# A change to a kernel

A Trainium2 kernel in raw Bass. Each change is traced through the code before it is run; then its result is given, and at the end why.

## The inputs

From the reference program:

~~~python
kernel_name = 'mk_seq_postln_d2_jaxref_r2_342a64'
~~~

The reference program's inputs, by name, type and shape:

~~~text
L0_attn_x: float32 [8, 1024, 512]
L0_attn_Wq: float32 [512, 128]
L0_attn_bq: float32 [128]
L0_attn_Wk: float32 [512, 128]
L0_attn_bk: float32 [128]
L0_attn_Wv: float32 [512, 128]
L0_attn_bv: float32 [128]
L0_attn_Wa: float32 [512, 1]
L0_attn_ba: float32 [1]
L0_attn_Wb: float32 [512, 1]
L0_attn_bb: float32 [1]
L0_attn_Wg: float32 [512, 128]
L0_attn_bg: float32 [128]
L0_attn_Wo: float32 [128, 512]
L0_attn_bo: float32 [512]
L0_ffn_qweights: int32 [6, 512, 512]
L0_ffn_scales: float32 [6, 512, 32]
L0_ffn_biases: float32 [6, 512]
L0_ffn_lora_a: float32 [6, 32, 512]
L0_ffn_lora_b: float32 [6, 512, 32]
L0_ffn_ln_gamma: float32 [3, 512]
L0_ffn_ln_beta: float32 [3, 512]
L1_attn_Wq: float32 [512, 512]
L1_attn_Wkv: float32 [512, 128]
L1_attn_Wk: float32 [128, 512]
L1_attn_Wv: float32 [128, 0]
L1_attn_Wo: float32 [512, 512]
L1_attn_q_g: float32 [32]
L1_attn_k_g: float32 [32]
L1_ffn_U1: float32 [512, 128]
L1_ffn_V1: float32 [128, 2048]
L1_ffn_b1: float32 [2048]
L1_ffn_U2: float32 [2048, 128]
L1_ffn_V2: float32 [128, 512]
L1_ffn_b2: float32 [512]
~~~

## The kernel

This version passes the check below. Parts that the changes do not touch are left out, as marked.

~~~python
import math
from contextlib import ExitStack
import concourse.bass as bass
from concourse import mybir
F32 = mybir.dt.float32
F32R = mybir.dt.float32r
I32 = mybir.dt.int32
U8 = mybir.dt.uint8
ALU = mybir.AluOpType
ACT = mybir.ActivationFunctionType
P = 128
LN_EPS = 1e-5
LO_ROW = 32
def wait(eng, sem, value):
    if isinstance(value, int) and value <= 0:
        return
    eng.wait_ge(sem, value)
# ... lines 18 to 41 left out
        batches, _, dim = shape
# ... lines 43 to 50 left out
        at = self.small_at = self.base + self.LAYERS * layer
# ... lines 52 to 65 left out
def delta_rule_and_weights(nc, x, w, consts, masks, x1, q, kept):
# ... lines 67 to 69 left out
    GB = 4
    GROUPS = batches // GB
    CHUNKS = steps // P
    LEVELS = P.bit_length() - 1
# ... lines 74 to 83 left out
    with nc.cleanup_on_exit(), ExitStack() as ctx:
        at_of = {}
        def lay(at, entries, limit=None):
# ... lines 87 to 98 left out
        gate, khat, bv, DT, A, qkA, qkT, XZ, S, x_in, x_res = ([None] * GROUPS for _ in range(11))
# ... lines 100 to 104 left out
        qkT[0], XZ[0], S[0] = lay(W_at[1], [("qkT0", [P, GB, 3, P], F32), ("XZ0", four_slots, F32), ("S0", [P, GB, 2, P], F32)], W_at[2])
# ... lines 106 to 113 left out
        mask, wo_st, sq = lay(kept.b_all_at, [("mask", [P, LEVELS, P], I32), ("wo_st", [P, dim], F32), ("sq", [P, P], F32)], kept.x_in_at)
# ... lines 115 to 121 left out
            ("wU", wide_tile, F32), ("PT", wide_tile, F32), ("og", wide_tile, F32), ("ogT_hi", wide_tile, F32R), ("ogT_lo", wide_tile, F32R),
# ... lines 123 to 129 left out
        ident = ident4[:, 0, :]
# ... lines 131 to 149 left out
        pair = [p[:, :].rearrange("p (s z n) -> p s z n", s=2, z=2) for p in p_pair]
        pair4 = [p[:, :].rearrange("p (s n) -> p s n", s=GB) for p in p_pair]
# ... lines 152 to 175 left out
        p_ab_parts = p_tr[0][0:LO_ROW + 2, :].rearrange("p (s n) -> p s n", s=GB)
        p_a0 = p_tr[1][:, 0:GB]
        p_ab = p_tr[0][:, 0:2 * GB].rearrange("p (s z) -> p s z", z=2)
        names = """consts_in mask_in w_ident w_in b_in bo_in res_done w_hi_done w_lo_done w_ab_zero w_ab_done ab_low_done ab_sum_done bank_written seeded filled
# ... lines 180 to 186 stand in the diff
            dequant_done rows_used wT_ps W_hi_done W_lo_done""".split()
        w_ = {n: sem(f"weights_{n}") for n in prep_names}
        q_in = [sem(f"weights_q_in{l}") for l in range(QLAYERS)]
        x_in_dma = [sem(f"x_in_dma{g}") for g in range(GROUPS)]
        x_res_dma = [sem(f"x_res_dma{g}") for g in range(GROUPS)]
        block = ctx.enter_context(nc.Block())
        STATES = GB * GROUPS * (CHUNKS - 1)
        def state_used(c):
            return not isinstance(c, int) or c < CHUNKS - 1
        def rows(dram, c, g):
            return dram[g * GB:(g + 1) * GB, bass.ds(c * P, P), :].rearrange("b p d -> p b d")
        def order(text):
            pieces = []
            for word in text.split():
                what, *i = word.rstrip("'").split(".")
                i = tuple(int(v) for v in i)
                pieces.append((what, i if len(i) > 1 else i[0], word.count("'")))
# ... lines 204 to 210 stand in the diff
            Y.3.0 T.3.0 Y.3.1 T.3.1 X.3.0 X.3.1
            Y.4.0 T.4.0 Y.4.1 T.4.1 X.4.0 X.4.1
            Y.5.0 T.5.0 Y.5.1 T.5.1 X.5.0 X.5.1
            Y.6.0 T.6.0 Y.6.1 T.6.1 inverse.0 z.2' inverse.1 z.3'""")
# ... lines 215 to 221 left out
        ORDER_PREVIOUS = with_more({
            ("norm", 1, 2): [("unit", 0, 0)] + dequants((0, 0)),
            ("norm", 3, 2): dequants((0, 1)),
            ("kh", 0, 0): dequants((0, 2), (0, 3))})
        ORDER_LAST = with_more({
            ("norm", 1, 2): dequants((1, 0)),
            ("norm", 3, 2): dequants((1, 1)),
            ("kh", 0, 0): dequants((1, 2), (1, 3)),
            ("kh", 1, 0): [("bv", 0, 0)],
            ("X", (1, 1), 0): dequants((2, 0)),
            ("X", (2, 0), 0): [("stats", 0, 1), ("la_hi", 0, 0), ("la_lo", 0, 0)],
            ("X", (2, 1), 0): dequants((2, 1)),
            ("X", (3, 0), 0): [("norm", 0, 1), ("la_hi", 1, 0)],
            ("X", (3, 1), 0): [("stats", 1, 1), ("la_lo", 1, 0), ("lb_hi", 0, 0), ("lb_hi", 1, 0)],
            ("X", (4, 0), 0): dequants((2, 2)) + [("lb_hi", 2, 0), ("lb_lo", 0, 0)],
            ("X", (4, 1), 0): [("norm", 1, 1), ("la_hi", 2, 0), ("la_lo", 2, 0)],
            ("X", (5, 0), 0): dequants((2, 3)) + [("la_hi", 3, 0), ("la_lo", 3, 0)],
            ("X", (5, 1), 0): dequants((3, 0)),
            ("inverse", 0, 0): [("KS", 0, 0)]})
        def tail(text):
            units = ((CHUNKS - 1, 1), (CHUNKS - 1, 0))
# ... lines 243 to 255 left out
        RING = [piece[:2] for piece in TAIL if piece[0] in ("lbT", "tile")]
        EARLY_PIECES = len([piece for piece in TAIL[:TAIL.index(("ogT", 0, (CHUNKS - 1, 1)))] if piece[0] in ("lbT", "tile")])
# ... lines 258 to 272 left out
        def ring_free(eng, *piece):
            n = RING.index(piece)
            bank = RING_BANK[n]
            if not ring_read(eng, bank, n):
                if bank is p_wide:
                    eng.wait_ge(s_["PT_done"], GROUPS * CHUNKS)
                elif bank is p_pair[0]:
                    eng.wait_ge(s_["inverse_done"], 2 * GROUPS * CHUNKS)
                elif bank is not p_tr[0] and bank is not p_tr[1]:
                    eng.wait_ge(s_["z_done"], GB * (GROUPS * CHUNKS - 1))
        def run(eng, pieces):
            def preparation(*rounds, order=ORDER):
                for what, i, behind in order:
                    if what in pieces and behind < len(rounds):
                        pieces[what](*rounds[behind], i)
            preparation((0, 0))
            preparation((0, 1), (0, 0))
            with eng.Fori(1, CHUNKS - 1) as c:
                preparation((c, 0), (c - 1, 1), (c - 1, 0))
                preparation((c, 1), (c, 0), (c - 1, 1))
            preparation((CHUNKS - 1, 0), (CHUNKS - 2, 1), (CHUNKS - 2, 0), order=ORDER_PREVIOUS)
            preparation((CHUNKS - 1, 1), (CHUNKS - 1, 0), (CHUNKS - 2, 1), order=ORDER_LAST)
            for what, i, unit in TAIL:
                if what in pieces:
                    pieces[what](*unit, i)
        @block.sync
        def _(sp):
# ... lines 300 to 311 left out
            def store(c, g):
                wait(sp, s_["x1_done"], GB * (GROUPS * c + g + 1))
                sp.dma_start(rows(x1, c, g), z[:, :, :]).then_inc(s_["x1_out"], 16)
            def load(c, g):
                wait(sp, s_["xT_ps"], GB * (GROUPS * c + g - 1))
# ... lines 317 to 336 left out
            sp.wait_ge(s_["xT_ps"], GB * (GROUPS * CHUNKS - 1))
# ... lines 338 to 340 left out
            sp.wait_ge(s_["xT_ps"], GB * GROUPS * CHUNKS)
# ... lines 342 to 344 left out
            sp.wait_ge(s_["proj_ps"], GB * GROUPS * CHUNKS)
            load_rows(3)
            load_la(la_st_early, slice(0, EARLY), "la_early_in")
            sp.wait_ge(s_["qkT_ps"], GB * GROUPS * CHUNKS)
            sp.wait_ge(s_["kbv_done"], 5 * GROUPS * CHUNKS)
            sp.dma_start(lb[:, :, :], q["lora_b"].rearrange("l (k p) r -> p (l k) r", p=P)).then_inc(w_["lb_in"], 16)
            store(CHUNKS - 1, 0)
            sp.wait_ge(s_["inverse_ps"], 2 * GROUPS * CHUNKS)
            for i, l in enumerate(kept.BIAS_LAYERS):
                sp.dma_start(kept.b_all[:, i, :], q["biases"][l:l + 1, :].to_broadcast([P, dim])).then_inc(w_["b_all_in"], 16)
            sp.wait_ge(s_["PT_ps"], GROUPS * CHUNKS)
# ... lines 356 to 358 left out
            sp.wait_ge(s_["og_done"], GROUPS * CHUNKS)
# ... lines 360 to 368 left out
            sp.wait_ge(s_["x1_out"], 16 * GROUPS * CHUNKS)
        @block.gpsimd
        def _(pool):
# ... lines 372 to 385 left out
            def root(c, g, h):
# ... lines 387 to 390 left out
            def identity(c, g, h):
                n = GROUPS * c + g
                if h == 0:
                    if not isinstance(n, int) or n > 1:
# ... lines 395 to 397 left out
            def kh(c, g, h):
                n = GROUPS * c + g
                half = slice(2 * h, 2 * h + 2)
                pool.wait_ge(s_["rn_done"], 4 * n + 2 * h + 1)
                pool.wait_ge(s_["ab_done"], n + 1)
                nc.gpsimd.tensor_tensor(rnb[:, half], rn[:, half], ab[:, half, 1], ALU.mult).then_inc(s_["rn_done"], 1)
            def qkA_(c, g, _):
# ... lines 405 to 410 stand in the diff
            def stats_(c, g, s):
                done = GB * (GROUPS * c + g) + s + 1
                pool.wait_ge(s_["mv_done"], done)
                nc.gpsimd.tensor_tensor(veps[:, s:s + 1], mv[:, s, 1:2], eps[:, s:s + 1], ALU.add).then_inc(s_["veps_done"], 1)
                pool.wait_ge(s_["veps_done"], done)
                nc.gpsimd.tensor_tensor(rstd[:, s:s + 1], veps[:, s:s + 1], minus_half[:, s:s + 1], ALU.pow).then_inc(s_["rstd_done"], 1)
            def residual(s):
                def piece(c, g, _):
                    if s == 0:
                        pool.wait_ge(x_res_dma[g], 16 * c + 16)
# ... lines 421 to 426 stand in the diff
            def la_lo(c, g, l):
                pool.wait_ge(w_["la_hi_done"], l + 1)
# ... lines 429 to 439 stand in the diff
                act.dma_start(w_st[:, :, j * P:(j + 1) * P], w[name].rearrange("(k p) c -> p k c", p=P)).then_inc(s_["w_in"], 16)
            for j, name in enumerate(("Wa", "Wb")):
                act.dma_start(w_st[:, :, PROJ + j:PROJ + j + 1], w[name].rearrange("(k p) c -> p k c", p=P), allow_slow_non_contiguous=True).then_inc(s_["w_in"], 16)
            act.dma_start(wo_st[:, :], w["Wo"]).then_inc(s_["w_in"], 16)
# ... lines 444 to 452 left out
            nc.scalar.activation(w_hi[:, :, :], w_st[:, :, :], ACT.Copy).then_inc(s_["w_hi_done"], 1)
            nc.scalar.activation(wo_hi[:, :], wo_st[:, :], ACT.Copy).then_inc(s_["w_hi_done"], 1)
            act.wait_ge(s_["b_in"], B_IN)
            act.wait_ge(s_["bank_written"], 2)
            def seed(c, g, s):
                n = GROUPS * c + g
                if s < 2:
                    wait(act, s_["z_done"], GB * (n - 1) - 1 + s)
                else:
                    act.wait_ge(s_["proj_done"], GB * n + s - 1)
                nc.scalar.activation(p_pj[s % 2][:, :], b_all[:, :], ACT.Copy).then_inc(s_["seeded"], 1)
            def xT(c, g, s):
                act.wait_ge(s_["xT_ps"], GB * (GROUPS * c + g) + s + 1)
                nc.scalar.activation(xT_hi[:, s, :, :], tr4[s % 2], ACT.Copy).then_inc(s_["xT_hi_done"], 1)
                seed(c, g, s)
            def square(c, g, s):
                n = GROUPS * c + g
                act.wait_ge(s_["proj_ps"], GB * n + s + 1)
                wait(act, s_["sq_done"], GB * n + s)
                nc.scalar.activation(sq[:, :], p_pj[s % 2][:, P:2 * P], ACT.Square,
                                     accum_out=ss[:, s:s + 1]).then_inc(s_["sq_done"], 1)
            def copy_(c, g, s):
                nc.scalar.activation(qkv[:, s, :], p_pj[s % 2][:, 0:3 * P], ACT.Copy)
                nc.scalar.activation(gate[g][:, s, :], p_pj[s % 2][:, 3 * P:4 * P], ACT.Sigmoid).then_inc(s_["proj_done"], 1)
            def ab_(c, g, _):
                act.wait_ge(s_["ab_ps"], GROUPS * c + g + 1)
                nc.scalar.activation(ab_low[:, :, :], p_ab_parts[LO_ROW:, :, :], ACT.Copy).then_inc(s_["ab_low_done"], 1)
# ... lines 480 to 482 left out
            def decay(c, g, _):
                act.wait_ge(s_["abT_ps"], GROUPS * c + g + 1)
                nc.scalar.activation(ab[:, :, :], p_ab, ACT.Copy).then_inc(s_["ab_done"], 1)
            def U(c, g, _):
                act.wait_ge(s_["UT_ps"], GROUPS * c + g + 1)
                nc.scalar.activation(UT[:, :, :], pair4[1], ACT.Copy).then_inc(s_["UT_done"], 1)
            def qkT_(c, g, s):
                act.wait_ge(s_["qkT_ps"], GB * (GROUPS * c + g) + s + 1)
                nc.scalar.activation(qkT[g][:, s, :, :], p_tr[s % 2][:, 0:3 * P].rearrange("p (j n) -> p j n", j=3),
                                     ACT.Copy).then_inc(s_["qkT_done"], 1)
# ... lines 493 to 498 stand in the diff
                if i < LEVELS - 1:
                    nc.scalar.activation(in_two(Z_both[:, h, :], i), T_ps_of(h, i), ACT.Copy).then_inc(s_["Z_done"], 1)
                else:
                    nc.scalar.activation(state(g, h)[:, Z_B:Z_A + 1, :], kk_halves[h], ACT.Copy).then_inc(s_["Z_done"], 1)
            def lb_hi(c, g, i):
                act.wait_ge(w_["lb_in"], 16)
                part = slice(2 * KT * i, 2 * KT * (i + 1))
                nc.scalar.activation(lb3[:, part, 0:2, :], lb[:, part, :].unsqueeze(2).to_broadcast([P, 2 * KT, 2, RANK]), ACT.Copy).then_inc(w_["lb_hi_done"], 1)
            def la_hi(c, g, l):
                act.wait_ge(w_["la_early_in" if l < EARLY else "la_late_in"], 48)
                nc.scalar.activation(of_layer(la_early, la_late, l), of_layer(la_st_early, la_st_late, l), ACT.Copy).then_inc(w_["la_hi_done"], 1)
            def lbT_(c, g, l):
                act.wait_ge(w_["lbT_ps"], l + 1)
                nc.scalar.activation(of_layer(lbT_early, lbT_late, l), ring_bank("lbT", l)[0:STACK, :], ACT.Copy).then_inc(w_["lbT_done"], 1)
            def tile(c, g, i):
# ... lines 514 to 520 stand in the diff
            dve.wait_ge(s_["w_hi_done"], 2)
            nc.vector.tensor_tensor(w_lo[:, :, :], w_st[:, :, 0:PROJ], as_f32(w_hi[:, :, 0:PROJ]), ALU.subtract).then_inc(s_["w_lo_done"], 1)
            dve.wait_ge(s_["w_ab_zero"], 1)
            nc.vector.tensor_copy(w_ab[:, :, 0:2], w_st[:, :, PROJ:]).then_inc(s_["w_ab_done"], 1)
            nc.vector.tensor_tensor(w_ab[:, :, LO_ROW:], w_st[:, :, PROJ:], as_f32(w_hi[:, :, PROJ:]), ALU.subtract).then_inc(s_["w_ab_done"], 1)
            nc.vector.tensor_tensor(wo_lo[:, :], wo_st[:, :], as_f32(wo_hi[:, :]), ALU.subtract).then_inc(s_["w_lo_done"], 1)
            settled = (s_["filled"], FILLED)
            dve.wait_ge(*settled)
            def xT(c, g, s):
                dve.wait_ge(s_["xT_hi_done"], GB * (GROUPS * c + g) + s + 1)
                nc.vector.tensor_tensor(xT_lo[:, s, :, :], tr4[s % 2], as_f32(xT_hi[:, s, :, :]),
                                        ALU.subtract).then_inc(s_["xT_lo_done"], 1)
            def ab_(c, g, _):
                if isinstance(c, int) and (c, g) == (0, 0):
# ... lines 535 to 538 left out
            def root(c, g, h):
# ... lines 540 to 543 left out
            def decay(c, g, _):
# ... lines 545 to 547 left out
                nc.vector.tensor_tensor_scan(DT[g][:, :, :].rearrange("p s n -> p (s n)"), p_wide[:, :],
                                             ident4[:, :, :].rearrange("p s n -> p (s n)"), 0.0, ALU.mult, ALU.add).then_inc(s_["scan_done"], 1)
            def kh(c, g, h):
# ... lines 551 to 555 left out
                nc.vector.tensor_tensor(kb[:, half, :], k, rnb[:, half].unsqueeze(2).to_broadcast([P, 2, P]), ALU.mult).then_inc(s_["kbv_done"], 1)
                nc.vector.tensor_tensor(khat[g][:, half, :], k, rn[:, half].unsqueeze(2).to_broadcast([P, 2, P]), ALU.mult).then_inc(s_["kbv_done"], 1)
            def A_(c, g, _):
                n = GROUPS * c + g
                dve.wait_ge(s_["a_first_done"], n + 1)
                nc.vector.tensor_tensor_scan(A[g][:, :, :].rearrange("p s n -> p (s n)"), p_wide[:, :],
                                             a_first[:, :, :].rearrange("p s n -> p (s n)"), 0.0, ALU.mult, ALU.add).then_inc(s_["scan_done"], 1)
            def bv_(c, g, _):
                nc.vector.tensor_tensor(bv[g][:, :, :], qkv[:, :, 2 * P:3 * P], ab[:, :, 1:2].to_broadcast([P, GB, P]), ALU.mult).then_inc(s_["kbv_done"], 1)
            def MnT_(c, g, h):
# ... lines 566 to 568 left out
                if isinstance(c, int) and (c, g, h) == (0, 0, 0):
# ... lines 570 to 572 left out
                    nc.vector.tensor_tensor(mask_both[:, 4:, :], mask_f32[:, 4:, :], pair4[1][:, 0:LEVELS - 4, :], ALU.add).then_inc(s_["mask_done"], 1)
# ... lines 574 to 576 left out
                nc.vector.scalar_tensor_tensor(MnT[:, two, :], kk_halves[h], -1.0, DT[g][:, two, :], ALU.mult, ALU.mult).then_inc(s_["MnT_done"], 1)
            mask_bits = mask_both[:, :, :].bitcast(I32)
            def X0(c, g, h):
# ... lines 580 to 586 left out
                nc.vector.copy_predicated(every_second(state(g, h)[:, X_A, :], 0), every_second(mask_bits[:, 0, :], 0),
                                          every_second(Y_ps_of[h], 0)).then_inc(s_["W0_done"], 1)
# ... lines 589 to 603 left out
            def KS(c, g, _):
# ... lines 605 to 607 left out
                nc.vector.tensor_tensor(bR[:, :, :], bv[g][:, :, :], wide, ALU.subtract).then_inc(s_["bR_done"], 1)
            def U(c, g, _):
                if not state_used(c):
                    return
                dve.wait_ge(s_["U_ps"], GROUPS * c + g + 1)
                nc.vector.tensor_tensor(wU[:, :, :], pair4[0], DT[g][:, :, P - 1:P].to_broadcast([P, GB, P]), ALU.mult).then_inc(s_["wU_done"], 1)
            def PT_(c, g, _):
                dve.wait_ge(s_["PT_ps"], GROUPS * c + g + 1)
                nc.vector.tensor_tensor(PT[:, :, :], wide, DT[g][:, :, :], ALU.mult).then_inc(s_["PT_done"], 1)
            def O(c, g, _):
                n = GROUPS * c + g
                dve.wait_ge(s_["O_ps"], n + 1)
# ... lines 620 to 626 stand in the diff
                nc.vector.tensor_tensor(ogT_lo[:, :, :], small, as_f32(ogT_hi[:, :, :]), ALU.subtract).then_inc(s_["ogT_lo_done"], 1)
            def z_(c, g, s):
                n = GROUPS * c + g
                if s == 0:
                    dve.wait_ge(s_["res_done"], GB * n + GB)
                    wait(dve, s_["x1_out"], 16 * n)
                dve.wait_ge(s_["attn_ps"], GB * n + s + 1)
                nc.vector.tensor_tensor(z[:, s, :], p_pj[s % 2][:, :], x_res[g][:, s, :], ALU.add).then_inc(s_["z_done"], 1)
            def stats_(c, g, s):
                n = GROUPS * c + g
                dve.wait_ge(s_["z_done"], GB * n + s + 1)
                nc.vector.bn_stats(stats[:, s, :], z[:, s, :]).then_inc(s_["stats_done"], 1)
# ... lines 639 to 644 stand in the diff
                nc.vector.tensor_scalar(z[:, s, :], z[:, s, :], mv[:, s, 0:1], rstd[:, s:s + 1],
                                        ALU.subtract, ALU.mult).then_inc(s_["x1_done"], 1)
            def unit_(c, g, _):
                dve.wait_ge(w_["scale_in"], 16)
                nc.vector.tensor_scalar(scale[:, :, :, :], scale[:, :, :, :], 1.0 / QUANT_STEP, None, ALU.mult).then_inc(w_["unit_done"], 1)
                dve.wait_ge(w_["unit_done"], 1)
            def dequant(c, g, i):
# ... lines 652 to 654 left out
                nc.vector.scalar_tensor_tensor(tile, tile.bitcast(I32), QUANT_STEP, scale[:, l, k, :].unsqueeze(2).to_broadcast([P, QGROUPS, dim // QGROUPS]),
                                               ALU.subtract, ALU.mult).then_inc(w_["dequant_done"], 1)
            def low(c, g, i):
                l, j = i
                dve.wait_ge(w_["W_hi_done"], KT * l + j + 1)
                nc.vector.tensor_tensor(kept.W_lo[l][:, j, :], ring_bank("tile", i)[:, :], as_f32(kept.W_hi[l][:, j, :]), ALU.subtract).then_inc(w_["W_lo_done"], 1)
            run(dve, {"xT": xT, "ab": ab_, "root": root, "decay": decay, "kh": kh, "A": A_, "bv": bv_, "MnT": MnT_, "W0": X0, "Y": Y, "X": X, "inverse": inverse, "KS": KS, "U": U, "PT": PT_, "O": O,
                      "ogT": ogT, "z": z_, "stats": stats_, "norm": norm, "unit": unit_, "dequant": dequant, "low": low})
        @block.tensor
        def _(pe):
# ... lines 665 to 667 left out
            for i in range(2):
                mm(p_pj[i][:, :], ident, ident4[:, :, :].rearrange("p s n -> p (s n)"), start=True, stop=True).then_inc(s_["bank_written"], 1)
            def xT(c, g, s):
# ... lines 671 to 675 left out
                for k in range(KT):
                    last = nc.tensor.transpose(tr4[s % 2][:, k, :], x_in[g][:, s, k * P:(k + 1) * P], ident)
                last.then_inc(s_["xT_ps"], 1)
            def proj(c, g, s):
# ... lines 680 to 692 left out
            def ab_(c, g, _):
# ... lines 694 to 701 left out
            def decay(c, g, _):
# ... lines 703 to 712 left out
            def qkT_(c, g, s):
                n = GROUPS * c + g
                if isinstance(c, int) and (c, g, s) == (0, 0, 0):
                    pe.wait_ge(s_["mask_f32_done"], 1)
                    for i in range(LEVELS):
                        last = nc.tensor.transpose(pair4[i // 4][:, i % 4, :], mask_f32[:, i, :], ident)
# ... lines 719 to 727 left out
                for j, src in enumerate((qkv[:, s, 0:P], kb[:, s, :], khat[g][:, s, :])):
                    last = nc.tensor.transpose(p_tr[s % 2][:, j * P:(j + 1) * P], src, ident)
                last.then_inc(s_["qkT_ps"], 1)
            def kk(c, g, h):
                n = GROUPS * c + g
                pe.wait_ge(s_["qkT_done"], GB * n + 2 * h + 2)
                for s in (2 * h, 2 * h + 1):
                    last = mm(kk_halves[h][:, s % 2, :], qkT[g][:, s, 2, :], qkT[g][:, s, 1, :], start=True, stop=True)
                last.then_inc(s_["kk_ps"], 1)
            def M(c, g, h):
                n = GROUPS * c + g
                pe.wait_ge(s_["MnT_done"], 2 * n + h + 1)
                if h == 0:
                    pe.wait_ge(s_["scan_done"], 2 * n + 2)
# ... lines 742 to 747 stand in the diff
                nc.tensor.transpose(X_ps_of[h], MnT[:, 2 * h + 1, :], ident).then_inc(s_["M_ps"], 1)
            def x_made(n, i, h):
                if i == 1:
                    pe.wait_ge(s_["W0_done"], 2 * n + h + 1)
                else:
                    pe.wait_ge(s_["X_done"], 2 * ((LEVELS - 2) * n + i - 2) + h + 1)
            def T(c, g, at):
                i, h = at
                x_made(GROUPS * c + g, i, h)
                nc.tensor.transpose(kk_halves[h][:, 0, :], state(g, h)[:, X_B, :], ident)
                nc.tensor.transpose(kk_halves[h][:, 1, :], state(g, h)[:, X_A, :], ident).then_inc(s_["Z_ps"], 1)
# ... lines 759 to 773 left out
                e = 2 * ((LEVELS - 1) * (GROUPS * c + g) + i - 1) + h + 1
                pe.wait_ge(s_["Z_done"], e)
                pe.wait_ge(s_["L_done"], e)
                mm(last_ps_of[h][:, 0, :], state(g, h)[:, Z_B, :], L[i][:, h, P // 2:], start=True, stop=True)
                mm(last_ps_of[h][:, 1, :], L[i][:, h, :], state(g, h)[:, Z_A, P // 2:], start=True, stop=True).then_inc(s_["inverse_ps"], 1)
# ... lines 779 to 785 stand in the diff
            def U(c, g, _):
                n = GROUPS * c + g
                pe.wait_ge(s_["inverse_done"], 2 * n + 2)
                pe.wait_ge(s_["bR_done"], n + 1)
                for s in range(GB):
                    last = mm(pair4[1][:, s, :], bR[:, s, :], inverse_T(g, s), start=True, stop=True)
                last.then_inc(s_["UT_ps"], 1)
                if not state_used(c):
                    return
                for s in range(GB):
                    last = mm(pair4[0][:, s, :], inverse_T(g, s), bR[:, s, :], start=True, stop=True)
                last.then_inc(s_["U_ps"], 1)
            def PT_(c, g, _):
                pe.wait_ge(s_["UT_done"], GROUPS * c + g + 1)
                for s in range(GB):
                    last = mm(wide[:, s, :], UT[:, s, :], qkT[g][:, s, 0, :], start=True, stop=True)
                last.then_inc(s_["PT_ps"], 1)
            def O(c, g, _):
# ... lines 804 to 807 left out
                for s in range(GB):
                    last = mm(small[:, s, :], PT[:, s, :], khat[g][:, s, :], start=False, stop=s == GB - 1, skip_group_check=True)
                last.then_inc(s_["O_ps"], 1)
            def S_(c, g, _):
                if not state_used(c):
                    return
# ... lines 814 to 823 stand in the diff
                    last = nc.tensor.transpose(small[:, s, :], og[:, s, :], ident)
                last.then_inc(s_["ogT_ps"], 1)
            def attn(c, g, s):
                n = GROUPS * c + g
                pe.wait_ge(s_["ogT_lo_done"], n + 1)
                if s >= 2:
                    pe.wait_ge(s_["z_done"], GB * n + s - 1)
                elif not isinstance(n, int) or n < GROUPS * CHUNKS - 1:
# ... lines 832 to 837 left out
                mm(out, ogT_lo[:, s, :], wo_hi[:, :], start=False, stop=True).then_inc(s_["attn_ps"], 1)
            def lbT_(c, g, l):
                if l == 0:
                    pe.wait_ge(w_["lb_lo_done"], 1)
                ring_free(pe, "lbT", l)
                for k in range(KT):
                    last = nc.tensor.transpose(ring_bank("lbT", l)[0:STACK, k * P:(k + 1) * P], as_f32(lb3[:, KT * l + k, :, :]).rearrange("p c r -> p (c r)"), ident)
                last.then_inc(w_["lbT_ps"], 1)
            def tile(c, g, i):
# ... lines 847 to 851 left out
                for k in range(KT):
                    last = mm(out[:, k * P:(k + 1) * P], rows_of[l % 4][:, k, j * P:(j + 1) * P], ident, start=k == 0, stop=False, is_transpose=True, skip_group_check=True)
# ... lines 854 to 859 left out
                   skip_group_check=True).then_inc(w_["wT_ps"], 1)
            def whole_banks(c, g, _):
                pe.wait_ge(s_["UT_done"], GROUPS * c + g + 1)
                pe.wait_ge(s_["ogT_lo_done"], GROUPS * c + g + 1)
# ... lines 864 to 870 stand in the diff
    LAYERS = kept.LAYERS
    BLOCKS = LAYERS // 2
    R = kept.R
    RT = R // P
# ... lines 875 to 877 left out
    with nc.cleanup_on_exit(), ExitStack() as ctx:
        at = [kept.free_at]
# ... lines 880 to 888 left out
        ident = kept.ident4[:, 0, :]
# ... lines 890 to 902 left out
        mv = per_stream("mv", [P, RT, 2])
        var = per_stream("var", [P, RT])
        rstd = per_stream("rstd", [P, RT])
# ... lines 906 to 908 left out
        S = [{n: sem(f"{n}_{m}") for n in names} for m in range(STREAMS)]
# ... lines 910 to 955 left out
        def run(eng, stages, order, closing):
            for what, m, b, i, behind in order:
                if not behind and what in stages:
                    stages[what](0, m, b, i)
            with eng.Fori(1, STEPS) as t:
                for what, m, b, i, behind in order:
                    if what in stages:
                        stages[what](t - behind, m, b, i)
            for word in closing.split():
                what, _, i = word.partition(".")
                i = int(i or 0)
                if what == "leave":
                    stages[what](STEPS - 1, 1, LAST, i)
                else:
                    stages[what](i)
# ... lines 971 to 973 left out
        def lin_free(eng, t, *piece):
# ... lines 975 to 980 left out
            wait(eng, S[m][signal], count)
# ... lines 982 to 1031 left out
        def _(pool):
            nc.gpsimd.memset(minus_half[:, :], -0.5).then_inc(filled, 1)
            mlp["fill"]()
            def scale_of(t, m, b, r, factor, add):
# ... lines 1036 to 1038 left out
                wait_apart(pool, s["mv_done"], n, (filled, 1))
                nc.gpsimd.tensor_scalar(var[m][:, c], v, factor, add, ALU.mult, ALU.add).then_inc(s["var_done"], 1)
                pool.wait_ge(s["var_done"], n)
                nc.gpsimd.tensor_tensor(rstd[m][:, c], var[m][:, c], minus_half[:, c], ALU.pow).then_inc(s["rstd_done"], 1)
# ... lines 1043 to 1049 left out
        def _(act):
            def enter(t, m, b, k):
                s = S[m]
                act.wait_ge(s["xT_ps"], KT * t + k + 1)
                nc.scalar.activation(h_hi[m][:, k, :], tr[k][:, :], ACT.Copy).then_inc(s["h_hi_done"], 1)
            def turn(t, m, b, k):
                s = S[m]
                n = KT * (BLOCKS * t + b) + k
                act.wait_ge(s["yT_ps"], n + 1)
                nc.scalar.activation(g_hi[m][:, k, :], tr[k][:, :], ACT.Gelu, bias=beta[:, b, k:k + 1], scale=gamma[:, b, k:k + 1])
                nc.scalar.activation(tr[k][:, :], tr[k][:, :], ACT.Gelu, bias=beta[:, b, k:k + 1], scale=gamma[:, b, k:k + 1]).then_inc(s["gelu_done"], 1)
            def down(t, m, b, k):
# ... lines 1062 to 1066 left out
                nc.scalar.activation(h_hi[m][:, k, :], h(m, k), ACT.Copy).then_inc(s["h_hi_done"], 1)
            def seed(t, m, b, r):
                lin_free(act, t, "up", m, b, r)
                nc.scalar.activation(lin_of["up", m, b, r][:, :], b_all[:, BIAS_LAYERS.index(2 * b), :], ACT.Copy).then_inc(S[m]["seeded"], 1)
# ... lines 1071 to 1080 left out
        def _(dve):
            dve.wait_ge(filled, 1)
            def split_h(t, m, at, k, src):
                s = S[m]
                dve.wait_ge(s["h_hi_done"], KT * (BLOCKS * t + at) + k + 1)
                nc.vector.tensor_tensor(h_lo[m][:, k, :], src, as_f32(h_hi[m][:, k, :]), ALU.subtract).then_inc(s["h_lo_done"], 1)
            def enter(t, m, b, k):
                split_h(t, m, 0, k, tr[k][:, :])
            def row_stats(t, m, b, r, src):
                s = S[m]
                n = RT * ((BLOCKS + 1) * t + b) + r
                nc.vector.bn_stats(stats[m][:, r, :], src).then_inc(s["stats_done"], 1)
                wait_apart(dve, s["stats_done"], n + 1, (filled, 1))
                nc.vector.bn_aggr(mv[m][:, r, :], stats[m][:, r, :]).then_inc(s["mv_done"], 1)
            def up(t, m, b, r):
# ... lines 1096 to 1098 left out
                if b == 0 and r == 0:
                    wait(dve, s["x_out"], 16 * t)
                for e in ([r - 1] if r else []) + ([r] if r == RT - 1 else []):
                    n = RT * ((BLOCKS + 1) * t + b) + e + 1
                    dve.wait_ge(s["mv_done"], n)
                    dve.wait_ge(s["rstd_done"], n)
                    nc.vector.tensor_scalar(y[m][:, e, :], lin_of["up", m, b, e][:, :], mv[m][:, e, 0:1], rstd[m][:, e:e + 1],
                                            ALU.subtract, ALU.mult).then_inc(s["lin_read"], 1)
            def turn(t, m, b, k):
                s = S[m]
                n = KT * (BLOCKS * t + b) + k + 1
                dve.wait_ge(s["gelu_done"], n)
                nc.vector.tensor_tensor(g_lo[m][:, k, :], tr[k][:, :], as_f32(g_hi[m][:, k, :]), ALU.subtract).then_inc(s["g_lo_done"], 1)
# ... lines 1112 to 1124 left out
            def leave(t, m, b, r):
# ... lines 1126 to 1129 left out
                nc.vector.tensor_tensor(y[m][:, r, :], lin_of["leave", m, b, r][:, :], y[m][:, r, :], ALU.add).then_inc(s["z_done"], 1)
                dve.wait_ge(s["z_done"], RT * t + r + 1)
                row_stats(t, m, BLOCKS, r, y[m][:, r, :])
                for e in ([r - 1] if r else []) + ([r] if r == RT - 1 else []):
                    n = RT * ((BLOCKS + 1) * t + BLOCKS) + e + 1
                    dve.wait_ge(s["mv_done"], n)
                    dve.wait_ge(s["rstd_done"], n)
                    nc.vector.tensor_scalar(y[m][:, e, :], y[m][:, e, :], mv[m][:, e, 0:1], rstd[m][:, e:e + 1],
                                            ALU.subtract, ALU.mult).then_inc(s["x3_done"], 1)
# ... lines 1139 to 1143 left out
        def _(pe):
            mm = nc.tensor.matmul
            def enter(t, m, b, k):
                s = S[m]
                if k == 0:
                    wait(pe, x_in_dma[m], 16 * t)
                if m == 0:
                    wait(pe, S[1]["g_lo_done"], KT * (BLOCKS * t - 1) + k + 1)
# ... lines 1152 to 1168 left out
            def turn(t, m, b, k):
                s = S[m]
                if k == 0:
                    pe.wait_ge(s["lin_read"], RT * (BLOCKS * t + b) + RT)
                if m == 1:
                    pe.wait_ge(S[0]["g_lo_done"], KT * (BLOCKS * t + b) + k + 1)
                elif b > 0:
                    pe.wait_ge(S[1]["g_lo_done"], KT * (BLOCKS * t + b - 1) + k + 1)
                else:
                    pe.wait_ge(S[1]["h_lo_done"], KT * BLOCKS * t + k + 1)
                for r in range(RT):
                    last = nc.tensor.transpose(tr[k][:, r * P:(r + 1) * P], y[m][:, r, k * P:(k + 1) * P], ident)
                last.then_inc(s["yT_ps"], 1)
# ... lines 1182 to 1231 left out
def low_rank_mlp(nc, sem_of, x3, w, out, kept, rows, tr, last_leaves, dead, at_of):
# ... lines 1233 to 1237 left out
    RT = R // P
# ... lines 1239 to 1275 left out
    eps, minus_half, stats, mv, veps, rstd = lay(at_of["free"], [
        ("eps", [P, RT], F32), ("minus_half", [P, RT], F32), ("stats", [P, RT, 6], F32), ("mv", [P, RT, 2], F32), ("veps", [P, RT], F32),
        ("rstd", [P, RT], F32)], nc.sbuf_usable_end)
    ident = kept.ident4[:, 0, :]
# ... lines 1280 to 1284 left out
    s_ = {n: sem(n) for n in names}
# ... lines 1286 to 1344 left out
    def gpsimd(pool):
        pool.wait_ge(*FILLED)
        def scale(t, i, r):
            n = RT * (2 * t + i) + r + 1
            pool.wait_ge(s_["mv_done"], n)
            nc.gpsimd.tensor_tensor(veps[:, r:r + 1], mv[:, r, 1:2], eps[:, r:r + 1], ALU.add).then_inc(s_["veps_done"], 1)
            pool.wait_ge(s_["veps_done"], n)
            nc.gpsimd.tensor_tensor(rstd[:, r:r + 1], veps[:, r:r + 1], minus_half[:, r:r + 1], ALU.pow).then_inc(s_["rstd_done"], 1)
# ... lines 1353 to 1356 left out
        def leave(t, i):
            for r in range(RT):
                scale(t, i, r)
            for r in range(RT):
                wait_apart(pool, s_["rstd_done"], RT * (2 * t + i) + r + 1, FILLED)
                nc.gpsimd.tensor_scalar(z[i][:, r, :], z[i][:, r, :], mv[:, r, 0:1], rstd[:, r:r + 1],
                                        ALU.subtract, ALU.mult).then_inc(s_["x_done"], 1)
# ... lines 1364 to 1371 left out
    def scalar(act):
        def weight(n):
            act.wait_ge(w_in[n], 16)
            nc.scalar.activation(w_hi[n][:], w_st[n][:], ACT.Copy).then_inc(s_["w_hi_done"], 1)
        def enter(u, k):
            act.wait_ge(s_["xT_ps"], KT * u + k + 1)
            nc.scalar.activation(xT_hi[:, k, :], p_io[k % 2][:, :], ACT.Copy).then_inc(s_["xT_hi_done"], 1)
        def enter_p(u, i):
            act.wait_ge(s_["p_ps"], u + 1)
            nc.scalar.activation(p_hi[i][:, :], p_p[:, :], ACT.Copy).then_inc(s_["p_hi_done"], 1)
        def leave_q(u, i):
            act.wait_ge(s_["g_used"], FT * u + FT)
            nc.scalar.activation(q_hi[:, :], p_q[i][:, :], ACT.Copy).then_inc(s_["q_hi_done"], 1)
# ... lines 1385 to 1405 left out
    def vector(dve):
        def low_part(n, i):
# ... lines 1408 to 1413 left out
            nc.vector.tensor_tensor(w_lo[n][at], w_st[n][at], as_f32(w_hi[n][at]), ALU.subtract).then_inc(s_[f"{n}_lo"], 1)
        def enter(u, k):
            dve.wait_ge(s_["xT_hi_done"], KT * u + k + 1)
            nc.vector.tensor_tensor(xT_lo[:, k, :], p_io[k % 2][:, :], as_f32(xT_hi[:, k, :]), ALU.subtract).then_inc(s_["xT_lo_done"], 1)
        def enter_p(u, i):
            dve.wait_ge(s_["p_hi_done"], u + 1)
            nc.vector.tensor_tensor(p_lo[i][:, :], p_p[:, :], as_f32(p_hi[i][:, :]), ALU.subtract).then_inc(s_["p_lo_done"], 1)
        def leave_q(u, i):
            dve.wait_ge(s_["q_hi_done"], u + 1)
            nc.vector.tensor_tensor(q_lo[:, :], p_q[i][:, :], as_f32(q_hi[:, :]), ALU.subtract).then_inc(s_["q_lo_done"], 1)
        def leave(t, i, r):
            u = 2 * t + i
            n = RT * u + r + 1
            if r == 0:
                dve.wait_ge(s_["res_done"], RT * u + RT)
                wait(dve, x_out[i], 16 * t)
            dve.wait_ge(s_["z_ps"], n)
            nc.vector.tensor_tensor(z[i][:, r, :], p_io[r % 2][:, :], x_res[i][:, r, :], ALU.add).then_inc(s_["z_done"], 1)
# ... lines 1432 to 1470 left out
        mm = nc.tensor.matmul
# ... lines 1472 to 1578 left out
~~~

## The check

Each version is built for the chip and then run in the instruction-level simulator with its race detector on. The run must end, and the outputs must be finite and agree with the reference within bounds. A version can fail by a data race, a semaphore race, a deadlock, NaN or inf, wrong values, a read of memory that it has not written, or a refusal by the build. The simulator fills memory that was never written with NaN and refuses most reads of bytes that still belong to an earlier tile. The race detector takes semaphore waits and drains, with what follows from them, as order. Queue order serves between TensorE's matmuls and transposes, except in the row-tile case below; on another engine it does not order a compute instruction's write after an earlier compute instruction's read, whatever the distance. It also counts as data races, when nothing orders them, two engines on one PSUM bank and 32-partition quadrant, reads included; two matmuls from different row tiles of one tiling mode into one bank and quadrant; and two Pool instructions in which different Q7 cores both read or both write the same 16 partitions, the cores being counted from each operand's start partition. A wait on an engine's compute instruction covers its earlier compute instructions. Most reads of SBUF or PSUM bytes last written under another tensor's name are refused, padding included.

## Change 1, to the kernel above

~~~diff
--- before.py
+++ after.py
@@ -180,7 +180,7 @@
             xT_ps xT_hi_done xT_lo_done ab_ps ab_row_done abT_ps row_zero proj_ps sq_done floor_done proj_done ab_done rn_done kbv_done
             qkT_ps qkT_done abc_ps a_first_done scan_done qkA_done kk_ps MnT_done M_ps W0_done
             x_ident mask_f32_done mask_ps mask_done M_both_done Y_ps L_done Z_ps Z_done X_ps X_done inverse_ps inverse_done KS_ps bR_done U_ps UT_ps wU_done UT_done PT_ps PT_done
-            S_ps S_done O_ps og_done ogT_ps ogT_hi_done ogT_lo_done attn_ps z_done stats_done mv_done
+            S_ps S_done ST_ps ST_done O_ps og_done ogT_ps ogT_hi_done ogT_lo_done attn_ps z_done stats_done mv_done
             veps_done rstd_done x1_done x1_out""".split()
         s_ = {n: sem(n) for n in names}
         prep_names = """scale_in unit_done small_in b_all_in lb_in la_early_in la_late_in x_first lb_hi_done lb_lo_done la_hi_done la_lo_done lbT_ps lbT_done
@@ -204,7 +204,7 @@
             return pieces
         ORDER = order("""
             bv.0' xT.0 xT.1 KS.0' proj.0 stats.0'' stats.1'' stats.2'' sq.0 copy.0 U.0' xT.2 proj.1 norm.0'' stats.3'' norm.1'' sq.1 copy.1 PT.0' xT.3 norm.2'' norm.3''
-            S.0' O.0' ab.0 root.0 proj.2 sq.2 copy.2 ogT.0' decay.0 kh.0
+            S.0' O.0' ab.0 root.0 proj.2 sq.2 copy.2 ogT.0' decay.0 turn.0' kh.0
             proj.3 sq.3 root.1 qkT.0 qkT.1 copy.3 attn.0' A.0 kh.1 kk.0 attn.1' MnT.0 qkT.2 qkT.3 qkA.0 z.0' M.0 W0.0 attn.2' z.1' kk.1 attn.3' MnT.1 M.1 W0.1
             Y.1.0 T.1.0 Y.1.1 T.1.1 X.1.0 X.1.1
             Y.2.0 T.2.0 Y.2.1 T.2.1 X.2.0 X.2.1
@@ -405,6 +405,7 @@
                 n = GROUPS * c + g
                 pool.wait_ge(s_["qkT_done"], GB * n + GB)
                 pool.wait_ge(s_["scan_done"], 2 * n + 2)
+                pool.wait_ge(s_["W0_done"], 2 * n + 2)
                 nc.gpsimd.tensor_tensor(
                     qkA[g][:, :, :, :], qkT[g][:, :, 0:2, :],
                     A[g][:, :, :].unsqueeze(2).to_broadcast([P, GB, 2, P]), ALU.mult).then_inc(s_["qkA_done"], 1)
@@ -421,6 +422,12 @@
                     nc.gpsimd.tensor_tensor(x_res[g][:, s, :], x_res[g][:, s, :], bo_all[:, :], ALU.add).then_inc(s_["res_done"], 1)
                 return piece
             pool.wait_ge(s_["bo_in"], 16)
+            def norm(c, g, s):
+                if state_used(c):
+                    return
+                pool.wait_ge(s_["rstd_done"], GB * (GROUPS * c + g) + s + 1)
+                nc.gpsimd.tensor_scalar(z[:, s, :], z[:, s, :], mv[:, s, 0:1], rstd[:, s:s + 1],
+                                        ALU.subtract, ALU.mult).then_inc(s_["x1_done"], 1)
             def lb_lo(c, g, _):
                 pool.wait_ge(w_["lb_hi_done"], 3)
                 nc.gpsimd.tensor_tensor(lb3[:, :, 2, :], lb[:, :, :], as_f32(lb3[:, :, 0, :]), ALU.subtract).then_inc(w_["lb_lo_done"], 1)
@@ -429,11 +436,12 @@
                 if l >= 2:
                     pool.wait_ge(w_["lb_lo_done"], 1)
                 pool.wait_ge(s_["rstd_done"], GB * (GROUPS * CHUNKS - 2) + min(l + 1, 2) if l < EARLY else GB * GROUPS * CHUNKS)
+                pool.wait_ge(s_["x1_done"], GB * (GROUPS * CHUNKS - 2) + (0, 1, 2, 2, GB + 3, GB + 4)[l])
                 la = of_layer(la_early, la_late, l)[A_LO, :]
                 nc.gpsimd.tensor_tensor(la, of_layer(la_st_early, la_st_late, l)[A_LO, :], as_f32(la), ALU.subtract).then_inc(w_["la_lo_done"], 1)
                 pool.wait_ge(w_["la_lo_done"], l + 1)
             run(pool, {"KS": residual(0), "U": residual(1), "PT": residual(2), "S": residual(3), "xT": identity, "root": root, "kh": kh, "qkA": qkA_, "stats": stats_,
-                       "lb_lo": lb_lo, "la_lo": la_lo})
+                       "norm": norm, "lb_lo": lb_lo, "la_lo": la_lo})
         @block.scalar
         def _(act):
             for j, name in enumerate(("Wq", "Wk", "Wv", "Wg")):
@@ -493,6 +501,11 @@
             def ogT(c, g, _):
                 act.wait_ge(s_["ogT_ps"], GROUPS * c + g + 1)
                 nc.scalar.activation(ogT_hi[:, :, :], small, ACT.Copy).then_inc(s_["ogT_hi_done"], 1)
+            def turn(c, g, _):
+                if not state_used(c):
+                    return
+                act.wait_ge(s_["ST_ps"], GROUPS * c + g + 1)
+                nc.scalar.activation(S[g][:, :, 1, :], pair4[0], ACT.Copy).then_inc(s_["ST_done"], 1)
             def T(c, g, at):
                 i, h = at
                 act.wait_ge(s_["Z_ps"], 2 * ((LEVELS - 1) * (GROUPS * c + g) + i - 1) + h + 1)
@@ -514,7 +527,7 @@
                 l, j = i
                 act.wait_ge(w_["wT_ps"], KT * l + j + 1)
                 nc.scalar.activation(kept.W_hi[l][:, j, :], ring_bank("tile", i)[:, :], ACT.Copy).then_inc(w_["W_hi_done"], 1)
-            run(act, {"xT": xT, "ab": ab_, "decay": decay, "sq": square, "copy": copy_, "U": U, "qkT": qkT_, "ogT": ogT, "T": T,
+            run(act, {"xT": xT, "ab": ab_, "decay": decay, "sq": square, "copy": copy_, "U": U, "qkT": qkT_, "turn": turn, "ogT": ogT, "T": T,
                       "lb_hi": lb_hi, "la_hi": la_hi, "lbT": lbT_, "tile": tile})
         @block.vector
         def _(dve):
@@ -620,7 +633,7 @@
                 nc.vector.tensor_tensor(og[:, :, :], small, gate[g][:, :, :], ALU.mult).then_inc(s_["og_done"], 1)
                 for s in range(GB if state_used(c) else 0):
                     dve.wait_ge(s_["S_ps"], 2 * n + s // 2 + 1)
-                    nc.vector.scalar_tensor_tensor(S[g][:, s, :, :], S[g][:, s, :, :], A[g][:, s, P - 1:P], pair[s // 2][:, s % 2, :, :],
+                    nc.vector.scalar_tensor_tensor(S[g][:, s, 0, :], S[g][:, s, 0, :], A[g][:, s, P - 1:P], pair[s // 2][:, s % 2, 0, :],
                                                    ALU.mult, ALU.add).then_inc(s_["S_done"], 1)
             def ogT(c, g, _):
                 dve.wait_ge(s_["ogT_hi_done"], GROUPS * c + g + 1)
@@ -639,6 +652,8 @@
                 wait_apart(dve, s_["stats_done"], GB * n + s + 1, settled)
                 nc.vector.bn_aggr(mv[:, s, :], stats[:, s, :]).then_inc(s_["mv_done"], 1)
             def norm(c, g, s):
+                if not state_used(c):
+                    return
                 done = GB * (GROUPS * c + g) + s + 1
                 dve.wait_ge(s_["mv_done"], done)
                 dve.wait_ge(s_["rstd_done"], done)
@@ -742,6 +757,7 @@
                     wait(pe, s_["S_done"], min(GB * n, STATES) if isinstance(n, int) else GB * n)
                     if isinstance(n, int) and n > 0:
                         pe.wait_ge(s_["UT_done"], n)
+                    wait(pe, s_["ST_done"], min(n, GROUPS * (CHUNKS - 1)) if isinstance(n, int) else n)
                     if isinstance(n, int) and n == 0:
                         pe.wait_ge(s_["mask_done"], 1)
                 nc.tensor.transpose(Y_ps_of[h], MnT[:, 2 * h, :], ident)
@@ -779,7 +795,7 @@
             def KS(c, g, _):
                 n = GROUPS * c + g
                 pe.wait_ge(s_["qkA_done"], n + 1)
-                wait(pe, s_["S_done"], GB * (n - 1))
+                wait(pe, s_["ST_done"], n - 1)
                 for s in range(GB):
                     last = mm(wide[:, s, :], qkA[g][:, s, 1, :], S[g][:, s, 1, :], start=True, stop=True)
                 last.then_inc(s_["KS_ps"], 1)
@@ -814,10 +830,17 @@
                 n = GROUPS * c + g
                 pe.wait_ge(s_["wU_done"], n + 1)
                 for s in range(GB):
-                    mm(pair[s // 2][:, s % 2, 0, :], wU[:, s, :], khat[g][:, s, :], start=True, stop=True)
-                    last = mm(pair[s // 2][:, s % 2, 1, :], khat[g][:, s, :], wU[:, s, :], start=True, stop=True)
+                    last = mm(pair[s // 2][:, s % 2, 0, :], wU[:, s, :], khat[g][:, s, :], start=True, stop=True)
                     if s % 2:
                         last.then_inc(s_["S_ps"], 1)
+            def turn(c, g, _):
+                if not state_used(c):
+                    return
+                n = GROUPS * c + g
+                pe.wait_ge(s_["S_done"], GB * n + GB)
+                for s in range(GB):
+                    last = nc.tensor.transpose(pair4[0][:, s, :], S[g][:, s, 0, :], ident)
+                last.then_inc(s_["ST_ps"], 1)
             def ogT(c, g, _):
                 pe.wait_ge(s_["og_done"], GROUPS * c + g + 1)
                 for s in range(GB):
@@ -864,7 +887,7 @@
                 for out in (p_small, p_pair[1]):
                     mm(out[:, :], la_late[:, 0, 0:P], lbT_late[:, 0, :], start=True, stop=True)
             run(pe, {"xT": xT, "ab": ab_, "proj": proj, "decay": decay, "qkT": qkT_, "kk": kk, "M": M, "Y": Y, "T": T, "X": X, "inverse": inverse,
-                     "KS": KS, "U": U, "PT": PT_, "S": S_, "O": O, "ogT": ogT, "attn": attn, "lbT": lbT_, "tile": tile, "whole_banks": whole_banks})
+                     "KS": KS, "U": U, "PT": PT_, "S": S_, "O": O, "turn": turn, "ogT": ogT, "attn": attn, "lbT": lbT_, "tile": tile, "whole_banks": whole_banks})
 def quantised_and_low_rank_steps(nc, x1, w, x3, w_last, out, kept):
     batches, chunk_steps, dim = x1.shape
     KT = dim // P
~~~

### Trace

Step 1. Hunks in order.
- Names: semaphores `ST_ps`, `ST_done`.
- ORDER: `turn.0'` goes after `decay.0`, before `kh.0`.
- Pool `qkA_`: wait on `W0_done` 2n+2.
- Pool `norm`: z, mv, rstd, `x1_done`, only for the last chunk.
- Pool `la_lo`: wait on `x1_done`, from a six-entry tuple; Pool run table gains norm.
- ACT `turn`: `pair4[0]` (bank p_pair[0]) to `S[g][:, :, 1, :]`, inc `ST_done`; run table.
- DVE `O`: state update on slot 0 only.
- DVE `norm`: returns in the last chunk.
- PE `M`: wait on `ST_done`. PE `KS`: `ST_done` replaces `S_done`. PE `S_`: z=1 matmul gone. PE `turn`: four transposes into `pair4[0]`; run table.

Step 2. Is the new slot 1 the same value? Formerly slot 0 gained `wU.T @ khat` and slot 1 gained `khat.T @ wU`, its transpose. Both were scaled by `A[g][:, s, P - 1:P]`, the decay broadcast over partitions. Transposing the updated slot 0 gives slot 1, provided both start as zero; the fill is left out, but KS of the first unit already reads slot 1, and that read is unchanged. The transpose of [P,P] F32 goes to 4 x 128 fp32 = 2048 bytes, exactly one bank; output dtype equals input dtype. `S_ps` still rises at s = 1 and 3, now on the z=0 matmul, and DVE reads only z=0. `S_done` still rises by 4 per unit. Values hold.

Step 3. Trips of turn. GROUPS is 2 by the tail's units; N = 2*CHUNKS.
- `preparation((0, 0))`: behind 1 is skipped, so there is no turn.
- `preparation((0, 1), (0, 0))`: turn of n=0 waits `S_done` 4; ST_ps 1, ST_done 1.
- Loop: turn of (c-1,1), then of (c,0); c is not int, so it runs.
- (CHUNKS-1,0): turn of (CHUNKS-2,1), n = N-3; total N-2.
- (CHUNKS-1,1): turn of (CHUNKS-1,0) returns on both PE and ACT.

`order` parses `turn.0'` to ("turn", 0, 1), and the with_more keys, such as ("kh",0,0), still exist. Counts match.

Step 4. Can KS read slot 1 too early or wait for ever? KS of unit n waits ST_done n-1, so units 0..n-2 are turned; the last writer of this group is n-2. At n=0 and 1 `wait` skips. In the loop at c=1, n=1 gives a register value 0, met at once. At n = N-1 it asks N-2, the exact total. The O lines that read the state are left out. If they use slot 0, the PE has itself waited `S_done` up to 4(n-1) inside turn of n-2. No count is out of reach.

Step 5. p_pair[0] in PSUM. Before turn of n, the DVE reads of `pair[s // 2]` end with S_done 4n+4, which PE awaits. `pair4[0]` was read by DVE U before `wU_done`, which S_ awaits. ACT U reads `pair4[1]`, another bank. Afterwards ACT reads p_pair[0] until ST_done. Which PE piece touches that bank next? In the passing order M is the next, at least as far as the printed pieces go: qkT writes p_tr, proj and attn p_pj, and the banks of `kk_halves` are left out. M of unit n now waits ST_done min(n, N-2) before writing; this covers turn of n-1. At n = N-2 it is N-2, at N-1 the min gives N-2. The mask transposes of qkT run only at n=0, before any turn. The bank is serial.

Step 6. SBUF order around S. ACT writes slot 1 after ST_ps; KS and O of the same unit come earlier on PE, and a wait on a PE instruction covers them. The next DVE write of slot 0 in this group is at n+2, behind `O_ps` n+3, later on PE than turn of n, so the transposes' reads are done. DVE writing slot 0 and ACT slot 1 touch different bytes. Closed by `dve.wait_ge(s_["O_ps"], n + 1)`.

Step 7. Could the new ACT and PE stops form a cycle? PE at turn needs DVE O of n-1, which needs `O_ps` and `S_ps`, both issued earlier in ORDER on PE, and gate. ACT at turn has already seeded through xT.3 and finished copy.2, ogT and decay; PE reaches turn without a later ACT piece among printed waits. ACT sq.3 follows and needs proj.3, after turn on PE. DVE's next pieces are not needed by turn. No cycle.

Step 8. Pool qkA waits W0_done 2n+2. What comes before W0.1? DVE z.0' needs `res_done` 4(n-1)+4: Pool pieces KS', U', PT', S', all before qkA in the round. `x1_out` for z of n-1 needs norms of n-2: DVE, or no Pool norm yet. M needs MnT, S_done, ST_done. The only printed PE use of `qkA_done` is KS: next round, or after inverse.0 in ORDER_LAST. Pool identity and kh come earlier too. W0_done rises by one per half, as `x_made` counts. It ends; part of X0 is left out.

Step 9. Pool norm operands. `tensor_scalar` with two [P,1] fp32 pointers, all SBUF: legal, and no PSUM. It waits rstd_done itself; Pool's earlier `mv_done` wait covers DVE's z write, bn_stats reads and mv write. In-place z is one instruction.

Does DVE overwrite mv or z of unit N-2 too early? DVE z of N-1 waits x1_out 16(N-1), the store waits x1_done 4(N-1), thus all four Pool norms. The bn_aggr of N-1 follows that z. Pool's own rstd rewrite for N-1 waits mv_done, behind the same chain. So the same-engine write after read is ordered.

Step 10. x1_done now has two incrementers. Can Pool raise it before DVE's last norm, of N-3? Pool's first norm rests on mv_done of unit N-2, whose bn_aggr stands after the norms'' of N-3 on DVE; the wait covers them. The store at 4(N-2) cannot be met by Pool's increments. No semaphore race.

Step 11. la_lo. A_LO starts off partition 0, so core sets differ from norm's, and the Trainium skill (GPSIMD Engine Reference) says consecutive Pool instructions are no barrier between cores. Pool order in ORDER_LAST: stats0, la_lo0, norm0, stats1, la_lo1, lb_lo, norm1, la_lo2, la_lo3. Waits over 4(N-2): 0, 1, 2, 2; issued norms before each: 0, 1, 2, 2. Exact. The following norm is held by `pool.wait_ge(w_["la_lo_done"], l + 1)`. For l=4 and 5 the waits are +7 and +8, needing norm 2 and then norm 3 of the last unit before them in TAIL. That text is left out, as is the late la load on SP; if la_lo4 stood earlier, Pool would block itself. The values 7 and 8 fit an interleaving of norm.2, la_lo.4, norm.3, la_lo.5, and the rstd wait for l >= EARLY already places all stats first.

Step 12. Could Pool's norms be starved? store(CHUNKS-1,0) needs Pool past la_lo 0..3, which need lb_in and la_early_in; SP issues both before that store. No cycle there.

Step 13. Weighing. No printed line shows a fault. The riskiest new access is ACT's read of p_pair[0] against PE's next write, closed by M's `ST_done` wait. The residual doubt is the unseen tail order against la_lo 4 and 5, which would be a deadlock. The forecast is a pass.

Verdict before the run: it passes the check (chance of passing: 83 in 100).

### Result

The version passed the check. It also gave the right result on a Trainium2 chip.

## Why change 1 passed

A near version failed with a data race:

~~~text
RaceCondition: Serialization hazard (Pool instruction with Q7 core 2 reading SBUF partitions 32-47 then Pool instruction with Q7 core 0 reading SBUF partitions 32-47): the earlier instruction is Pool instruction #314 and engine Pool is only synchronized with Pool instructions through #313 when the current instruction issues; two Q7 cores both reading, or both writing, the same 16 SBUF partitions at the same time can corrupt data and hang the Pool engine (seen on trn2 hardware). Make the Pool engine wait for the earlier instruction's completion before it issues the current one.
Earlier instruction:
[cut]
~~~

From that version to this one:

~~~diff
--- before.py
+++ after.py
@@ -437,4 +437,5 @@
                     pool.wait_ge(w_["lb_lo_done"], 1)
                 pool.wait_ge(s_["rstd_done"], GB * (GROUPS * CHUNKS - 2) + min(l + 1, 2) if l < EARLY else GB * GROUPS * CHUNKS)
+                pool.wait_ge(s_["x1_done"], GB * (GROUPS * CHUNKS - 2) + (0, 1, 2, 2, GB + 3, GB + 4)[l])
                 la = of_layer(la_early, la_late, l)[A_LO, :]
                 nc.gpsimd.tensor_tensor(la, of_layer(la_st_early, la_st_late, l)[A_LO, :], as_f32(la), ALU.subtract).then_inc(w_["la_lo_done"], 1)
~~~

The place most likely to break is Pool's last chunk, where `norm` now alternates with `la_lo`. `norm` reads `z[:, s, :]` from partition 0, so core 2 reads partitions 32-47. `la_lo` reads `[A_LO, :]`; the definition of `A_LO` is left out, but a start at 32 makes core 0 read the same 16.

The message states the deciding rule: two Q7 cores reading the same 16 partitions need a completion wait between the instructions. The GPSIMD page adds that consecutive Pool instructions are no barrier between cores.

The added `pool.wait_ge(s_["x1_done"], ...)` supplies that wait. For `la_lo` 0 to 3 its offsets 0, 1, 2, 2 equal the number of unit N-2 norms already issued (N = `GROUPS * CHUNKS`).

The near version lacks only this line. The likely pair is `norm` 1 (#314), then `la_lo` 2. `la_lo` 2 waits `lb_lo_done` 1, which matches "through #313" if #313 is `lb_lo`. Its `rstd_done` wait stays at +2, raised before `norm` 1. For `la_lo` 1 the +2 wait already covers `norm` 0, since `stats` 1 follows it on Pool. In the other direction, `pool.wait_ge(w_["la_lo_done"], l + 1)` protects each following norm.

The trace in hindsight. The forecast was right. Step 11 decided it: it set the tuple against the issued norms and named the hazard between core sets. Recounted, the offsets 0, 1, 2, 2 agree, and the +7 and +8 mean norms 2 and 3 of unit N-1.

One phrase of step 4 is false where the Fori runs a trip, and the step's own next sentence corrects it: "at n=0 and 1 `wait` skips". KS of n=1 is then met in the loop, where the register value 0 is issued as a wait and met at once; only n=0 skips.

Step 11 guessed the start of `A_LO` and the place of `la_lo` 4 and 5 in `TAIL`. Step 5 rested on unprinted bank assignments of `kk_halves`. The pass settles the doubt about a self-block in the tail.

To carry over. When work moves to Pool between instructions whose operands start at a different partition, check for each pair that a completion wait covers the latest earlier instruction, since a wait on an older signal may stop one short.
